# A change to a kernel

A Trainium2 kernel in Tile for eight cores. Each change is traced through the code before it is run; then its result is given, and at the end why.

## The inputs

From the reference program:

~~~python
kernel_name = 'mk_sandwich_d1_jaxref_r4_e679bc'
_drawn_inputs = setup_float32
def setup_float32(seed: int=0):
    np.random.seed(seed)
    _w = jnp.asarray
    def _L0_attn_setup():
        import jax, jax.numpy as jnp
        import numpy as np
        HIDDEN = 512
        N_HEADS = 16
        HEAD_DIM = HIDDEN // N_HEADS
        BATCH = 2
        SEQ = 512
        key = jax.random.key(0)
        ks = jax.random.split(key, 9)
        std = HIDDEN ** (-0.5)
        inp = {'hidden_states': jax.random.normal(ks[0], (BATCH, SEQ, HIDDEN), dtype=jnp.float32), 'q_w': jax.random.normal(ks[1], (HIDDEN, HIDDEN), dtype=jnp.float32) * std, 'k_w': jax.random.normal(ks[2], (HIDDEN, HIDDEN), dtype=jnp.float32) * std, 'v_w': jax.random.normal(ks[3], (HIDDEN, HIDDEN), dtype=jnp.float32) * std, 'o_w': jax.random.normal(ks[4], (HIDDEN, HIDDEN), dtype=jnp.float32) * std, 'q_b': jnp.zeros((HIDDEN,), dtype=jnp.float32), 'k_b': jnp.zeros((HIDDEN,), dtype=jnp.float32), 'v_b': jnp.zeros((HIDDEN,), dtype=jnp.float32), 'o_b': jnp.zeros((HIDDEN,), dtype=jnp.float32)}
        return inp
    _L0_attn_in = _L0_attn_setup()
    def _L0_ffn_setup():
        import jax, jax.numpy as jnp
        import numpy as np
        HIDDEN = 512
        INTER = 2048
        BATCH, LOCAL_SEQ = (2, 1024)
        key = jax.random.key(0)
        k1, k2, k3 = jax.random.split(key, 3)
        h_shard = jax.random.normal(k1, (BATCH, LOCAL_SEQ, HIDDEN), dtype=jnp.float32)
        w_gate_up = jax.random.normal(k2, (2 * INTER, HIDDEN), dtype=jnp.float32) * 0.02
        w_down = jax.random.normal(k3, (HIDDEN, INTER), dtype=jnp.float32) * 0.02
        return {'h_shard': h_shard, 'w_gate_up': w_gate_up, 'w_down': w_down}
    _L0_ffn_in = _L0_ffn_setup()
    _d = {'L0_attn_hidden_states': _L0_attn_in['hidden_states'], 'L0_attn_q_w': _L0_attn_in['q_w'], 'L0_attn_k_w': _L0_attn_in['k_w'], 'L0_attn_v_w': _L0_attn_in['v_w'], 'L0_attn_o_w': _L0_attn_in['o_w'], 'L0_attn_q_b': _L0_attn_in['q_b'], 'L0_attn_k_b': _L0_attn_in['k_b'], 'L0_attn_v_b': _L0_attn_in['v_b'], 'L0_attn_o_b': _L0_attn_in['o_b'], 'L0_ffn_w_gate_up': _L0_ffn_in['w_gate_up'], 'L0_ffn_w_down': _L0_ffn_in['w_down']}
    _x0 = _d['L0_attn_hidden_states']
    _d['L0_attn_hidden_states'] = jax.random.normal(jax.random.fold_in(jax.random.key(0), 1), (2, 1024, 512), dtype=_x0.dtype)
    del _x0
    return _d
def setup_float32(seed=0):
    import zlib
    import numpy as np
    out = dict(_drawn_inputs(seed))
    spreads = {'L0_attn_q_b': (0.0, 0.1),
     'L0_attn_k_b': (0.0, 0.1),
     'L0_attn_v_b': (0.0, 0.1),
     'L0_attn_o_b': (0.0, 0.1)}
    factors = {}
    for name, (base, spread) in spreads.items():
        noise = np.random.default_rng([zlib.crc32(name.encode()), seed]).standard_normal(out[name].shape)
        drawn = base * np.exp(spread * noise) if base else spread * noise
        out[name] = jnp.asarray(drawn.astype(out[name].dtype))
    for name, factor in factors.items():
        out[name] = (out[name] * factor).astype(out[name].dtype)
    return out
def setup_inputs():
    return {k: jnp.asarray(v).astype(jnp.bfloat16) for k, v in setup_float32(0).items()}
~~~

## The kernel

This version passes the check below.

~~~python
from concourse import mybir, bass
from concourse.libnrt import PhysicalAddress, get_dma_mask_from_physical, logical_to_physical_core_id
ET = mybir.EngineType
ALU = mybir.AluOpType
AF = mybir.ActivationFunctionType
BF = mybir.dt.bfloat16
F32 = mybir.dt.float32
EPS = 1e-5
SCALE = 1.0 / (32.0 ** 0.5)
GROUPS = [list(range(8))]
def input_shard_spec():
    r8 = ("core_a", "core_b", "hbm")
    j4 = ("core_b", "hbm")
    return {
        "L0_attn_hidden_states": ("core_a", None, None),
        "L0_attn_q_w": (j4, None),
        "L0_attn_k_w": (j4, None),
        "L0_attn_v_w": (j4, None),
        "L0_attn_q_b": (j4,),
        "L0_attn_k_b": (j4,),
        "L0_attn_v_b": (j4,),
        "L0_attn_o_w": (r8, None),
        "L0_ffn_w_gate_up": (r8, None),
        "L0_ffn_w_down": (None, r8),
    }
def peer_of(arm, rank):
    base = arm.logical - arm.logical % 8
    ph = logical_to_physical_core_id(base + rank, node_id_4=arm.node_id_4, trn_type="TRN2")
    return ph, PhysicalAddress.from_phys(ph)
def kernel(tc, ins, outs):
    nc = tc.nc
    x_in = ins["L0_attn_hidden_states"]
    out = outs[0]
    with (
        tc.sbuf_pool(name="const", bufs=1) as cp,
        tc.sbuf_pool(name="work", bufs=2) as wp,
        tc.sbuf_pool(name="pp", bufs=16) as ppool,
        tc.psum_pool(name="big", bufs=4) as big,
        tc.psum_pool(name="acc", bufs=1) as accp,
        tc.manual_schedule(),
    ):
        xt = cp.tile([128, 8, 512], BF, name="xt")
        xown = cp.tile([128, 2, 512], BF, name="xown")
        wq_raw = cp.tile([128, 3, 512], BF, name="wq_raw")
        o_raw = cp.tile([64, 512], BF, name="o_raw")
        gu_raw = cp.tile([128, 4, 512], BF, name="gu_raw")
        d_raw = cp.tile([128, 4, 256], BF, name="d_raw")
        qb = cp.tile([128, 1], BF, name="qb")
        kb = cp.tile([128, 1], BF, name="kb")
        qb32 = cp.tile([128, 1], F32, name="qb32")
        kb32 = cp.tile([128, 1], F32, name="kb32")
        vb = cp.tile([128, 128], BF, name="vb")
        ob = cp.tile([1, 512], BF, name="ob")
        ident = cp.tile([128, 128], BF, name="ident")
        trim = cp.tile([128, 128], BF, name="trim")
        ones = cp.tile([128, 128], BF, name="ones")
        onesj = cp.tile([128, 4, 32], BF, name="onesj")
        sel = cp.tile([128, 4, 4, 32], BF, name="sel")
        mhalf = cp.tile([128, 4], F32, name="mhalf")
        wqkvT = cp.tile([128, 3, 4, 128], BF, name="wqkvT")
        wa_snd = cp.tile([128, 256 + 1024], BF, name="wa_snd")
        wa = cp.tile([128, 8, 256 + 1024], BF, name="wa")
        wb_snd = cp.tile([128, 1024], BF, name="wb_snd")
        wbf = cp.tile([128, 8, 1024], BF, name="wbf")
        d_snd = cp.tile([128, 1024], BF, name="d_snd")
        wdf = cp.tile([128, 8, 1024], BF, name="wdf")
        o_snd = wa_snd[:, :256].rearrange("p (h c) -> p h c", h=4)
        wo = wa[:, :, :256].rearrange("p r (h c) -> p r h c", h=4)
        wgu = [w.rearrange("p r (q h c) -> p q r h c", q=2, h=4) for w in (wa[:, :, 256:], wbf[:])]
        wd = wdf[:].rearrange("p r (b h) -> p r b h", b=2)
        xnT = [cp.tile([128, 4, 4, 128], BF, name=f"xnT{t}") for t in range(2)]
        qT = [cp.tile([128, 512], BF, name=f"qT{t}") for t in range(2)]
        kT = [cp.tile([128, 512], BF, name=f"kT{t}") for t in range(2)]
        vv = [cp.tile([128, 4, 128], BF, name=f"vv{t}") for t in range(2)]
        at_snd = [cp.tile([128, 4, 128], BF, name=f"at_snd{t}") for t in range(2)]
        at_rcv = [cp.tile([128, 4, 128], BF, name=f"at_rcv{t}") for t in range(2)]
        fin = [[cp.tile([128, 256], BF, name=f"fin{t}{c}") for c in range(2)] for t in range(2)]
        fall = [[cp.tile([128, 8, 256], BF, name=f"fall{t}{c}") for c in range(2)] for t in range(2)]
        xv = x_in[0].rearrange("(n p) f -> p n f", p=128)
        guv = ins["L0_ffn_w_gate_up"].rearrange("(a p) h -> p a h", p=128)
        for n in range(4):
            nc.sync.dma_start(out=xt[:, n], in_=xv[:, n])
        for n in (0, 1):
            nc.sync.dma_start(out=wq_raw[:, n, :], in_=ins[f"L0_attn_{'qkv'[n]}_w"][:, :])
        nc.sync.dma_start(out=gu_raw[:, 0:2], in_=guv[:, 0:2])
        nc.sync.dma_start(out=o_raw[:], in_=ins["L0_attn_o_w"][:, :])
        nc.sync.dma_start(out=qb[:], in_=ins["L0_attn_q_b"].rearrange("(p o) -> p o", o=1))
        nc.sync.dma_start(out=kb[:], in_=ins["L0_attn_k_b"].rearrange("(p o) -> p o", o=1))
        nc.sync.dma_start(out=wq_raw[:, 2, :], in_=ins["L0_attn_v_w"][:, :])
        for n in (4, 6):
            nc.sync.dma_start(out=xt[:, n : n + 2], in_=xv[:, n : n + 2])
        nc.sync.dma_start(out=vb[:], in_=ins["L0_attn_v_b"].rearrange("(o f) -> o f", o=1).to_broadcast([128, 128]))
        nc.sync.dma_start(out=gu_raw[:, 2:4], in_=guv[:, 2:4])
        nc.sync.dma_start(out=d_raw[:], in_=ins["L0_ffn_w_down"].rearrange("(a p) i -> p a i", p=128))
        nc.sync.dma_start(out=ob[:], in_=ins["L0_attn_o_b"].rearrange("(o f) -> o f", o=1))
        pid = nc.sync.partition_id()
        xo = x_in[0].rearrange("(t k p) f -> k p t f", t=2, k=4, p=128)
        nc.sync.dma_start(out=xown[:], in_=xo[bass.ds(pid % 4, 1)].rearrange("k p t f -> p (k t) f"))
        nc.vector.memset(ones[:], 1.0)
        nc.vector.memset(mhalf[:], -0.5)
        nc.scalar.preload_act_table_set("exp_and_others")
        nc.gpsimd.memset(ident[:], 0.0)
        nc.gpsimd.affine_select(out=ident[:], in_=ident[:], compare_op=ALU.not_equal, fill=1.0, base=0, pattern=[[-1, 128]], channel_multiplier=1)
        nc.gpsimd.memset(trim[:], 1.0)
        nc.gpsimd.affine_select(out=trim[:], in_=trim[:], compare_op=ALU.is_ge, fill=0.0, base=0, pattern=[[1, 128]], channel_multiplier=-1)
        nc.gpsimd.memset(sel[:], 0.0)
        nc.gpsimd.affine_select(out=sel[:], in_=sel[:], compare_op=ALU.not_equal, fill=1.0, base=0, pattern=[[-1, 4], [-32, 4], [0, 32]], channel_multiplier=1)
        nc.gpsimd.memset(onesj[:], 0.0)
        for j in range(4):
            nc.gpsimd.memset(onesj[:].rearrange("p j (a b) -> p j a b", b=4)[:, j, :, j], 1.0)
        def warm_up(tile, n):
            for _ in range(n):
                nc.tensor.matmul(tile, ones[:], ones[:].unsqueeze(1).to_broadcast([128, 4, 128]), start=True, stop=True)
        def stats(src, tag):
            st = wp.tile([128, 6], F32, name=f"st_{tag}")
            mv = wp.tile([128, 2], F32, name=f"mv_{tag}")
            rs = wp.tile([128, 1], F32, name=f"rs_{tag}")
            ve = wp.tile([128, 1], F32, name=f"ve_{tag}")
            nc.vector.bn_stats(st[:], src)
            nc.vector.bn_aggr(mv[:], st[:])
            nc.vector.tensor_scalar(ve[:], mv[:, 1:2], EPS, None, ALU.add)
            nc.gpsimd.tensor_tensor(rs[:], ve[:], mhalf[:, 0:1], ALU.pow)
            return mv, rs
        def transposes(srcs, width, tag="big"):
            pt = (big if tag == "big" else accp).tile([128, 8, 128], BF, name="pt", tag=tag)
            for i, s in enumerate(srcs):
                nc.tensor.transpose(pt[:, i, :width], s, ident[: s.shape[0], : s.shape[0]])
            return pt[:, : len(srcs), :width]
        def exchange_attention(cc, t, sem):
            for arm in tc.SwitchCoreId([ET.Pool], n=128):
                r = arm.logical % 8
                tr = []
                for k in range(4):
                    _, pa = peer_of(arm, r // 4 * 4 + k)
                    tr.append(bass.RemoteDMATransfer(
                        dma_engine_mask=0xF << (4 * k), srcs=[at_snd[t][:, k]],
                        dsts=[bass.Dst(at_rcv[t][:, r % 4], rid=pa.rid, pnc=pa.pnc, write_sem=sem.sem)]))
                cc.remote_dma_fused(tr)
            cc.wait_inc(sem, 16, acquire=[at_rcv[t][:]])
        def to_rank0(cc, t, sems):
            for arm in tc.SwitchCoreId([ET.Pool], n=128):
                r = arm.logical % 8
                ph, pa = peer_of(arm, 0)
                mask = get_dma_mask_from_physical(int(arm) % 128, ph)
                for c in range(2):
                    cc.remote_dma_fused([bass.RemoteDMATransfer(
                        dma_engine_mask=mask, srcs=[fin[t][c][:]],
                        dsts=[bass.Dst(fall[t][c][:, r], rid=pa.rid, pnc=pa.pnc, write_sem=sems[c % len(sems)].sem)])])
                if r == 0:
                    n = sum(get_dma_mask_from_physical(peer_of(arm, q)[0], ph).bit_count() for q in range(8))
                    if len(sems) == 1:
                        cc.wait_inc(sems[0], 2 * n, acquire=[fall[t][0][:], fall[t][1][:]])
                    else:
                        for c in range(2):
                            cc.wait_inc(sems[c], n, acquire=[fall[t][c][:]])
        st0 = cp.tile([128, 8, 6], F32, name="st0")
        mv0 = cp.tile([128, 8, 2], F32, name="mv0")
        ve0 = cp.tile([128, 8], F32, name="ve0")
        rs0 = cp.tile([128, 8], F32, name="rs0")
        junk = cp.tile([128, 512], BF, name="junk")
        sums = cp.tile([128, 2, 2], F32, name="sums")
        msq = cp.tile([128, 2], F32, name="msq")
        xns = cp.tile([128, 8, 512], BF, name="xns")
        with tc.collective(replica_groups=GROUPS, shared_outs=[t[:] for t in (wa, wbf, wdf, *at_rcv, *fall[0], *fall[1])], sems=8) as cc:
            s_wa, s_at0, s_wb, s_wd, s_at1, *s_out = cc.sems
            wt = big.tile([128, 512], F32, name="wt", tag="big")
            warm_up(wt[:], 11)
            def ln0_sums(t):
                n = 4 * t + 3
                nc.scalar.activation(junk[:], xt[:, n, :], AF.Identity, accum_out=sums[:, 0, t : t + 1])
                nc.scalar.activation(junk[:], xt[:, n, :], AF.Square, accum_out=sums[:, 1, t : t + 1])
            def ln0_stats(n):
                nc.vector.bn_stats(st0[:, n, :], xt[:, n, :])
                nc.vector.bn_aggr(mv0[:, n, :], st0[:, n, :])
            def ln0_eps(a, b):
                nc.vector.tensor_scalar(ve0[:, a:b], mv0[:, a:b, 1], EPS, None, ALU.add)
            def ln0_small(t):
                n = 4 * t + 3
                nc.vector.tensor_scalar(mv0[:, n, 0:1], sums[:, 0, t : t + 1], 1.0 / 512, None, ALU.mult)
                nc.vector.tensor_tensor(msq[:, t : t + 1], mv0[:, n, 0:1], mv0[:, n, 0:1], ALU.mult)
                nc.vector.tensor_scalar(ve0[:, n : n + 1], sums[:, 1, t : t + 1], 1.0 / 512, EPS, ALU.mult, ALU.add)
                nc.vector.tensor_tensor(ve0[:, n : n + 1], ve0[:, n : n + 1], msq[:, t : t + 1], ALU.subtract)
            def ln0_pow(a, b):
                nc.gpsimd.tensor_tensor(rs0[:, a:b], ve0[:, a:b], mhalf[:, : b - a], ALU.pow)
            def ln0_apply(n):
                nc.vector.tensor_scalar(xns[:, n, :], xt[:, n, :], mv0[:, n, 0:1], rs0[:, n : n + 1], ALU.subtract, ALU.mult)
            def ln0_turn(n, tag, copy):
                pt = transposes([xns[:, n + j, 128 * i : 128 * i + 128] for j in range(2) for i in range(4)], 128, tag)
                copy(xnT[n // 4][:, n % 4 : n % 4 + 2].rearrange("p j h f -> p (j h) f"), pt)
            def attn_weight(i, tag, copy):
                copy(wqkvT[:, i], transposes([wq_raw[:, i, 128 * h : 128 * h + 128] for h in range(4)], 128, tag))
            def gate_up_weight(g, tag, copy):
                pt = transposes([gu_raw[:, 2 * g + q, 128 * h : 128 * h + 128] for q in range(2) for h in range(4)], 128, tag)
                copy((wb_snd[:] if g else wa_snd[:, 256:]).rearrange("p (q c) -> p q c", c=128), pt)
            def down_weight(tag):
                pt = transposes([d_raw[:, a, 128 * b : 128 * b + 128] for b in range(2) for a in range(4)], 128, tag)
                nc.vector.tensor_copy(d_snd[:].rearrange("p (a f) -> p a f", f=128), pt)
            def proj(i, t, tag, engine):
                pq = accp.tile([128, 512], F32, name=f"pq{i}", tag=tag)
                for h in range(4):
                    nc.tensor.matmul(pq[:], wqkvT[:, i, h, :], xnT[t][:, :, h, :], start=h == 0, stop=h == 3)
                dst, bias = ((qT, qb32), (kT, kb32))[i]
                if engine is nc.scalar:
                    nc.scalar.activation(dst[t][:], pq[:], AF.Identity, bias=bias[:])
                else:
                    nc.vector.tensor_scalar(dst[t][:], pq[:], bias[:], None, ALU.add)
            pvs = {}
            def val(t, js):
                if 0 in js:
                    pvs[t] = accp.tile([128, 4, 128], F32, name="pv", tag="po1")
                for j in js:
                    for h in range(4):
                        nc.tensor.matmul(pvs[t][:, j, :], xnT[t][:, j, h, :], wqkvT[:, 2, h, :], start=h == 0, stop=h == 3)
            def val_out(t):
                nc.vector.tensor_tensor(vv[t][:], pvs[t][:], vb[:].unsqueeze(1).to_broadcast([128, 4, 128]), ALU.add)
            steps = [(0, kts) for kts in ([0], [1], [2, 3])] + [(1, kts) for kts in ([0], [1], [2], [3], [4], [5], [6, 7])]
            accs = {}
            probs = {}
            def spans(step):
                t, kts = steps[step]
                at = 0
                for kt in kts:
                    j0 = max(0, kt - 4 * t)
                    w = 512 - 128 * j0
                    yield kt, j0, at, w
                    at += w
            def score(step, h):
                t, kts = steps[step]
                sc = big.tile([128, 512], F32, name="sc", tag="big")
                for kt, j0, at, w in spans(step):
                    nc.tensor.matmul(sc[:, at : at + w], kT[kt // 4][32 * h : 32 * h + 32, 128 * (kt % 4) : 128 * (kt % 4) + 128],
                                     qT[t][32 * h : 32 * h + 32, 128 * j0 :], start=True, stop=True)
                pt = ppool.tile([128, 512], BF, name="P")
                nc.scalar.activation(pt[:, : at + w], sc[:, : at + w], AF.Exp, scale=SCALE)
                probs[step, h] = pt
            def masks(step):
                t, kts = steps[step]
                for h in range(4):
                    for kt, j0, at, w in spans(step):
                        if kt >= 4 * t:
                            p = probs[step, h][:, at : at + 128]
                            if t:
                                nc.vector.tensor_tensor(p, p, trim[:], ALU.mult)
                            else:
                                nc.gpsimd.affine_select(out=p, in_=p, compare_op=ALU.is_ge, fill=0.0, base=0, pattern=[[1, 128]], channel_multiplier=-1)
            def values(step):
                t, kts = steps[step]
                if kts[0] == 0:
                    accs[t] = (accp.tile([128, 512], F32, name="po", tag=f"po{t}"), accp.tile([128, 128], F32, name="ps", tag=f"ps{t}"))
                po, ps = accs[t]
                for kt, j0, at, w in spans(step):
                    for h in range(4):
                        nc.tensor.matmul(po[32 * h : 32 * h + 32, 128 * j0 :], vv[kt // 4][:, kt % 4, 32 * h : 32 * h + 32], probs[step, h][:, at : at + w],
                                         start=kt == 0, stop=kt == 4 * t + 3)
            def row_sums(step):
                t, kts = steps[step]
                po, ps = accs[t]
                for kt, j0, at, w in spans(step):
                    for j in range(j0, 4):
                        for h in range(4):
                            nc.tensor.matmul(ps[32 * h : 32 * h + 32, :], onesj[:, j, :], probs[step, h][:, at + 128 * (j - j0) : at + 128 * (j - j0) + 128],
                                             start=kt == 0 and j == 0, stop=kt == 4 * t + 3 and j == 3)
            def attend(step, *between):
                for h in range(4):
                    score(step, h)
                    if h < len(between):
                        between[h]()
                masks(step)
            def skip():
                pass
            def pv(step):
                return lambda: values(step)
            def sums_of(step):
                return lambda: row_sums(step)
            def normalize(t):
                po, ps = accs[t]
                rec = wp.tile([128, 128], BF, name="rec")
                pc = wp.tile([128, 512], F32, name="pc")
                nc.scalar.copy(pc[:], po[:])
                with nc.allow_low_precision("probabilities are bf16"):
                    nc.vector.reciprocal(rec[:], ps[:])
                rb = big.tile([128, 4, 128], F32, name="rb", tag="big")
                for j in range(4):
                    nc.tensor.matmul(rb[:, j, :], sel[:, j].rearrange("p h d -> p (h d)"), rec[:], start=True, stop=True)
                nc.vector.tensor_tensor(at_snd[t][:].rearrange("p j f -> p (j f)"), pc[:], rb[:].rearrange("p j f -> p (j f)"), ALU.mult)
            mvx = cp.tile([128, 2, 2], F32, name="mvx")
            vxe = cp.tile([128, 2], F32, name="vxe")
            def own_stats():
                for t in range(2):
                    st = wp.tile([128, 6], F32, name="st_x")
                    nc.vector.bn_stats(st[:], xown[:, t, :])
                    nc.vector.bn_aggr(mvx[:, t, :], st[:])
                nc.vector.tensor_scalar(vxe[:], mvx[:, :, 1], EPS, None, ALU.add)
            def post_steps(t):
                po = accp.tile([128, 512], F32, name="pop", tag=f"po{t}")
                nc.tensor.matmul(po[:], ones[0:1, :], ob[:], start=True, stop=False)
                yield
                for k in range(4):
                    nc.tensor.matmul(po[:], at_rcv[t][:, k, :], wo[:, :, k, :], start=False, stop=k == 3)
                mv1, rs1 = stats(po[:], "b")
                cj = wp.tile([128, 512], F32, name="cj")
                cov = wp.tile([128, 1], F32, name="cov")
                nc.vector.scalar_tensor_tensor(cj[:], po[:], mv1[:, 0:1], xown[:, t, :], ALU.subtract, ALU.mult, accum_out=cov[:])
                nc.vector.tensor_scalar(cov[:], cov[:], 2.0 / 512, None, ALU.mult)
                yield
                ve = wp.tile([128, 1], F32, name="ve_c")
                rs2 = wp.tile([128, 1], F32, name="rs_c")
                nc.vector.scalar_tensor_tensor(ve[:], mv1[:, 1:2], rs1[:], cov[:], ALU.mult, ALU.add)
                nc.vector.scalar_tensor_tensor(ve[:], ve[:], rs1[:], vxe[:, t : t + 1], ALU.mult, ALU.add)
                nc.gpsimd.tensor_tensor(rs2[:], ve[:], mhalf[:, 0:1], ALU.pow)
                xr = wp.tile([128, 512], F32, name="xr")
                nc.vector.scalar_tensor_tensor(xr[:], po[:], rs1[:], xown[:, t, :], ALU.mult, ALU.add)
                c1 = wp.tile([128, 1], F32, name="c1")
                m2 = wp.tile([128, 1], F32, name="m2")
                nc.vector.tensor_tensor(c1[:], mv1[:, 0:1], rs1[:], ALU.mult)
                nc.vector.tensor_tensor(m2[:], c1[:], mvx[:, t, 0:1], ALU.add)
                yield
                xn = wp.tile([128, 512], BF, name="xn2")
                nc.vector.tensor_scalar(xn[:], xr[:], m2[:], rs2[:], ALU.subtract, ALU.mult)
                yield
                xn2T = wp.tile([128, 4, 128], BF, name="xn2T")
                pt = transposes([xn[:, 128 * i : 128 * i + 128] for i in range(4)], 128, f"ps{t}")
                nc.vector.tensor_copy(xn2T[:], pt)
                x1 = wp.tile([128, 512], F32, name="x1")
                nc.gpsimd.tensor_scalar(x1[:], xr[:], c1[:], None, ALU.subtract)
                yield x1, xn2T
            acts = {}
            def gate_up(t, xn2T, p):
                if p == 0:
                    acts[t] = wp.tile([128, 4, 4, 128], BF, name="act")
                gu = []
                for u in range(2):
                    pg = big.tile([128, 4, 128], F32, name="pg", tag="big")
                    for rr in range(4):
                        for h in range(4):
                            nc.tensor.matmul(pg[:, rr, :], wgu[p // 2][:, p % 2, 4 * u + rr, h, :], xn2T[:, h, :], start=h == 0, stop=h == 3)
                    gu.append(pg)
                sg = wp.tile([128, 4, 128], F32, name="sg")
                nc.scalar.activation(sg[:], gu[0][:], AF.Tanh, scale=0.5)
                hg = wp.tile([128, 4, 128], F32, name="hg")
                nc.vector.scalar_tensor_tensor(hg[:], sg[:], 1.0, gu[0][:], ALU.add, ALU.mult)
                nc.vector.scalar_tensor_tensor(acts[t][:, p], hg[:], 0.5, gu[1][:], ALU.mult, ALU.mult)
            def down(t, x1, between=lambda p: None):
                act = acts[t]
                pd = [accp.tile([128, 256], F32, name=f"pd{c}", tag=f"{n}{t}") for c, n in enumerate(("po", "ps"))]
                st = wp.tile([128, 2, 6], F32, name="st_d")
                for i, (ps_, c) in enumerate((((0, 1, 2), 0), ((0, 1, 2), 1), ((3,), 0), ((3,), 1))):
                    for p in ps_:
                        for rr in range(4):
                            it = 4 * rr + p
                            nc.tensor.matmul(pd[c][:], act[:, p, rr, :], wd[:, it // 2, it % 2, 256 * c : 256 * c + 256], start=p + rr == 0, stop=p + rr == 6)
                    if ps_ == (3,):
                        nc.vector.bn_stats(st[:, c, :], pd[c][:])
                    between(i)
                mv = wp.tile([128, 2], F32, name="mv_d")
                rs = wp.tile([128, 1], F32, name="rs_d")
                ve = wp.tile([128, 1], F32, name="ve_d")
                nc.vector.bn_aggr(mv[:], st[:].rearrange("p c s -> p (c s)"))
                nc.vector.tensor_scalar(ve[:], mv[:, 1:2], EPS, None, ALU.add)
                nc.gpsimd.tensor_tensor(rs[:], ve[:], mhalf[:, 0:1], ALU.pow)
                y = wp.tile([128, 2, 256], F32, name="y")
                for c in range(2):
                    nc.vector.tensor_scalar(y[:, c, :], pd[c][:], mv[:, 0:1], None, ALU.subtract)
                for c in range(2):
                    nc.vector.scalar_tensor_tensor(fin[t][c][:], y[:, c, :], rs[:], x1[:, 256 * c : 256 * c + 256], ALU.mult, ALU.add)
            ln0_stats(0)
            ln0_stats(1)
            ln0_eps(0, 2)
            ln0_pow(0, 2)
            ln0_sums(0)
            attn_weight(0, "po0", nc.scalar.copy)
            attn_weight(1, "ps0", nc.scalar.copy)
            gate_up_weight(0, "po1", nc.scalar.copy)
            ln0_stats(2)
            ln0_eps(2, 3)
            ln0_small(0)
            ln0_pow(2, 4)
            ln0_apply(0)
            ln0_apply(1)
            ln0_turn(0, "big", nc.scalar.copy)
            ln0_apply(2)
            ln0_apply(3)
            nc.vector.tensor_copy(o_snd, transposes([o_raw[:, 128 * h : 128 * h + 128] for h in range(4)], 64, "ps1"))
            cc.remote_dma_broadcast_einops(wa[:], wa_snd[:], remote_sem=s_wa, repeat="R p f -> S p R f")
            cc.wait_inc(s_wa, 16, acquire=[wa[:]])
            ln0_turn(2, "big", nc.vector.tensor_copy)
            nc.vector.tensor_copy(qb32[:], qb[:])
            nc.vector.tensor_copy(kb32[:], kb[:])
            attn_weight(2, "ps1", nc.vector.tensor_copy)
            ln0_sums(1)
            proj(0, 0, "po0", nc.scalar)
            proj(1, 0, "ps0", nc.scalar)
            ln0_stats(4)
            ln0_stats(5)
            ln0_stats(6)
            ln0_eps(4, 7)
            ln0_small(1)
            ln0_pow(4, 8)
            val(0, (0, 1, 2))
            for n in range(4, 8):
                ln0_apply(n)
            attend(0)
            val(0, (3,))
            ln0_turn(4, "ps0", nc.vector.tensor_copy)
            attend(1)
            ln0_turn(6, "po0", nc.vector.tensor_copy)
            val_out(0)
            attend(2)
            proj(0, 1, "ps1", nc.vector)
            values(0)
            row_sums(0)
            values(1)
            row_sums(1)
            def finish0():
                values(2)
                row_sums(2)
                normalize(0)
            def weights():
                gate_up_weight(1, "ps0", nc.vector.tensor_copy)
            attend(3, skip, finish0)
            exchange_attention(cc, 0, s_at0)
            proj(1, 1, "ps1", nc.vector)
            weights()
            cc.remote_dma_broadcast_einops(wbf[:], wb_snd[:], remote_sem=s_wb, repeat="R p f -> S p R f")
            cc.wait_inc(s_wb, 16, acquire=[wbf[:]])
            val(1, (0, 1, 2, 3))
            val_out(1)
            own_stats()
            attend(4)
            values(3)
            row_sums(3)
            down_weight("ps0")
            cc.remote_dma_broadcast_einops(wdf[:], d_snd[:], remote_sem=s_wd, repeat="R p f -> S p R f")
            cc.wait_inc(s_wd, 16, acquire=[wdf[:]])
            post = post_steps(0)
            next(post)
            attend(5, skip, pv(4), skip, sums_of(4))
            next(post)
            attend(6, skip, pv(5), skip, sums_of(5))
            next(post)
            next(post)
            attend(7, skip, pv(6), skip, sums_of(6))
            state0 = next(post)
            attend(8, skip, pv(7), skip, sums_of(7))
            gate_up(0, state0[1], 0)
            attend(9, skip, pv(8), skip, sums_of(8))
            gate_up(0, state0[1], 1)
            values(9)
            row_sums(9)
            normalize(1)
            exchange_attention(cc, 1, s_at1)
            gate_up(0, state0[1], 2)
            gate_up(0, state0[1], 3)
            post = post_steps(1)
            made = []
            def during(p):
                made.append(next(post))
                if p == 2:
                    made.append(next(post))
            down(0, state0[0], between=during)
            to_rank0(cc, 0, s_out[:1])
            for p in range(4):
                gate_up(1, made[-1][1], p)
            down(1, made[-1][0])
            to_rank0(cc, 1, s_out[1:])
        ov = out.rearrange("b (t j p) (c f) -> t c b p j f", t=2, j=4, p=128, c=2)
        for t in range(2):
            with tc.If(pid == 0):
                for c in range(2):
                    for b in range(2):
                        nc.sync.dma_start(out=ov[t, c, b], in_=fall[t][c][:, 4 * b : 4 * b + 4])
~~~

## The check

Each version is built for the chip and then run in the instruction-level simulator with its race detector on. The run must end, and the outputs must be finite and agree with the reference within bounds. A version can fail by a data race, a semaphore race, a deadlock, NaN or inf, wrong values, a read of memory that it has not written, or a refusal by the build. The simulator fills memory that was never written with NaN and refuses most reads of bytes that still belong to an earlier tile. Tile gives a tile its slot at its first write; tiles of one tag take their slots in the order in which the code first writes them, while other ready work may be reordered; a deadlock over slots is found when the kernel is built.

## Change 1, to the kernel above

~~~diff
--- before.py
+++ after.py
@@ -207,7 +207,7 @@
             pvs = {}
             def val(t, js):
                 if 0 in js:
-                    pvs[t] = accp.tile([128, 4, 128], F32, name="pv", tag="po1")
+                    pvs[t] = accp.tile([128, 4, 128], F32, name="pv", tag=("po1", "ps0")[t])
                 for j in js:
                     for h in range(4):
                         nc.tensor.matmul(pvs[t][:, j, :], xnT[t][:, j, h, :], wqkvT[:, 2, h, :], start=h == 0, stop=h == 3)
@@ -263,22 +263,22 @@
             def attend(step, *between):
                 for h in range(4):
                     score(step, h)
-                    if h < len(between):
-                        between[h]()
+                    for call in between[h] if h < len(between) else ():
+                        call()
                 masks(step)
-            def skip():
-                pass
-            def pv(step):
-                return lambda: values(step)
-            def sums_of(step):
-                return lambda: row_sums(step)
-            def normalize(t):
+            def do(f, *args):
+                return lambda: f(*args)
+            recs = {}
+            def invert(t):
                 po, ps = accs[t]
                 rec = wp.tile([128, 128], BF, name="rec")
                 pc = wp.tile([128, 512], F32, name="pc")
                 nc.scalar.copy(pc[:], po[:])
                 with nc.allow_low_precision("probabilities are bf16"):
                     nc.vector.reciprocal(rec[:], ps[:])
+                recs[t] = rec, pc
+            def normalize(t):
+                rec, pc = recs[t]
                 rb = big.tile([128, 4, 128], F32, name="rb", tag="big")
                 for j in range(4):
                     nc.tensor.matmul(rb[:, j, :], sel[:, j].rearrange("p h d -> p (h d)"), rec[:], start=True, stop=True)
@@ -392,61 +392,52 @@
             proj(1, 0, "ps0", nc.scalar)
             ln0_stats(4)
             ln0_stats(5)
+            ln0_eps(4, 6)
+            ln0_pow(4, 6)
             ln0_stats(6)
-            ln0_eps(4, 7)
+            ln0_eps(6, 7)
             ln0_small(1)
-            ln0_pow(4, 8)
+            ln0_pow(6, 8)
             val(0, (0, 1, 2))
             for n in range(4, 8):
                 ln0_apply(n)
-            attend(0)
-            val(0, (3,))
-            ln0_turn(4, "ps0", nc.vector.tensor_copy)
-            attend(1)
+            attend(0, [do(ln0_turn, 4, "ps0", nc.vector.tensor_copy)], [], [do(val, 0, (3,))])
             ln0_turn(6, "po0", nc.vector.tensor_copy)
             val_out(0)
-            attend(2)
-            proj(0, 1, "ps1", nc.vector)
-            values(0)
-            row_sums(0)
-            values(1)
-            row_sums(1)
-            def finish0():
-                values(2)
-                row_sums(2)
-                normalize(0)
-            def weights():
-                gate_up_weight(1, "ps0", nc.vector.tensor_copy)
-            attend(3, skip, finish0)
+            attend(1)
+            attend(2, [], [], [do(proj, 0, 1, "ps1", nc.vector)])
+            own_stats()
+            for step in (0, 1):
+                values(step)
+                row_sums(step)
+            attend(3, [], [do(values, 2), do(row_sums, 2), do(invert, 0)])
+            attend(4, [], [do(normalize, 0)], [], [do(proj, 1, 1, "ps1", nc.vector)])
             exchange_attention(cc, 0, s_at0)
-            proj(1, 1, "ps1", nc.vector)
-            weights()
+            attend(5, [do(gate_up_weight, 1, "ps0", nc.vector.tensor_copy)], [], [do(values, 3), do(row_sums, 3)])
             cc.remote_dma_broadcast_einops(wbf[:], wb_snd[:], remote_sem=s_wb, repeat="R p f -> S p R f")
             cc.wait_inc(s_wb, 16, acquire=[wbf[:]])
-            val(1, (0, 1, 2, 3))
-            val_out(1)
-            own_stats()
-            attend(4)
-            values(3)
-            row_sums(3)
-            down_weight("ps0")
+            post = post_steps(0)
+            next(post)
+            made = []
+            def step_post():
+                made.append(next(post))
+            attend(6, [], [step_post], [do(val, 1, (0, 1, 2, 3)), do(val_out, 1)])
+            attend(7, [do(values, 4), do(row_sums, 4)], [], [do(down_weight, "ps0")], [do(values, 5), do(row_sums, 5)])
             cc.remote_dma_broadcast_einops(wdf[:], d_snd[:], remote_sem=s_wd, repeat="R p f -> S p R f")
             cc.wait_inc(s_wd, 16, acquire=[wdf[:]])
-            post = post_steps(0)
-            next(post)
-            attend(5, skip, pv(4), skip, sums_of(4))
-            next(post)
-            attend(6, skip, pv(5), skip, sums_of(5))
-            next(post)
-            next(post)
-            attend(7, skip, pv(6), skip, sums_of(6))
-            state0 = next(post)
-            attend(8, skip, pv(7), skip, sums_of(7))
+            step_post()
+            step_post()
+            attend(8, [], [do(values, 6), do(row_sums, 6)])
+            step_post()
+            state0 = made[-1]
+            attend(9, [do(values, 7), do(row_sums, 7)])
             gate_up(0, state0[1], 0)
-            attend(9, skip, pv(8), skip, sums_of(8))
-            gate_up(0, state0[1], 1)
+            values(8)
+            row_sums(8)
             values(9)
             row_sums(9)
+            invert(1)
+            gate_up(0, state0[1], 1)
             normalize(1)
             exchange_attention(cc, 1, s_at1)
             gate_up(0, state0[1], 2)
@@ -454,9 +445,10 @@
             post = post_steps(1)
             made = []
             def during(p):
-                made.append(next(post))
-                if p == 2:
+                if p < 3:
                     made.append(next(post))
+            made.append(next(post))
+            made.append(next(post))
             down(0, state0[0], between=during)
             to_rank0(cc, 0, s_out[:1])
             for p in range(4):
~~~

### Trace

1. Hunks in order.
   - `val`: the tag for t=1 moves from "po1" to "ps0" (PSUM, `accp`, one slot per tag).
   - `attend`: `between` entries become lists of calls. `skip`, `pv` and `sums_of` go; `do` arrives.
   - `normalize` splits into `invert` (reads po and ps, writes `rec` and `pc`) and `normalize` (matmuls into `rb`, writes `at_snd`).
   - LN0: eps and pow for 4..7 become (4,6) and (6,7)/(6,8).
   - Main order: `ln0_turn`, `val`, `proj`, `own_stats`, `values`, `row_sums`, `gate_up_weight(1)`, `down_weight` and the steps of `post_steps(0)` move. The collectives keep their semaphores.
   - Tail: `invert(1)` precedes `gate_up(0, ..., 1)`. Two `next(post)` calls run before `down(0, ...)`, and `during` advances only for p < 3.

2. LN0. `ln0_eps(4, 6)` writes ve0[4:6] from mv0 of `ln0_stats(4)` and `(5)`, then `ln0_pow(4, 6)` uses `mhalf[:, : 2]`. `ln0_eps(6, 7)` writes column 6, `ln0_small(1)` writes column 7 (n = 7), and `ln0_pow(6, 8)` reads both. Columns 4..7 of rs0 are written before `ln0_apply(4..7)`.

3. Tag "ps0", bank by bank. The order of tiles is `attn_weight(1)`, `proj(1, 0)`, `ln0_turn(4)` (first list of attend(0)), ps of t=0 (`row_sums(0)` to `row_sums(2)`), `gate_up_weight(1)` (attend(5) h=0), `val(1)` (attend(6) h=2), `down_weight` (attend(7) h=2), the transposes of post 0 (after attend(8)), and pd1 of `down(0)`. Is any still read when the next is written? The t=0 ps is last read by `nc.vector.reciprocal(rec[:], ps[:])` in `invert(0)`, attend(3) h=1, two steps before `gate_up_weight(1)`. `val_out(1)` follows `val(1)` in one list. Every transpose has its copy next to it. No wait points backwards.

4. Tag "po0": `attn_weight(0)`, `proj(0, 0)`, `ln0_turn(6)` after attend(0), po of t=0 from `values(0)`, then `pop`, first written at `next(post)` after attend(5). `invert(0)` does `nc.scalar.copy(pc[:], po[:])` in attend(3). `pop` is last read by `xr` in the third post step, long before `down(0)`.

5. Tags "po1" and "ps1". po1: `gate_up_weight(0)`, `val(0)` (`val_out(0)` after attend(0)), po of t=1 from `values(3)` in attend(5), then post 1. Could the old placement of `val(1)` on po1 collide with the open t=1 accumulation? It now runs at attend(6), after `values(3)`, but on ps0, so the tag change is what keeps po1 whole. ps1: o transposes, `attn_weight(2)`, `proj(0, 1)` in attend(2), `proj(1, 1)` in attend(4) h=3, then `row_sums(3)` in attend(5). Both projections are evacuated inside `proj`. The t=1 po and ps are released by `invert(1)`, before post 1 writes po1 and ps1.

6. "P" has 16 slots, four per step, so attend(s) needs the probabilities of step s-4 consumed.
   - attend(4) needs step 0: `values(0)`, `row_sums(0)` come before attend(3).
   - attend(6) needs step 2, consumed in attend(3).
   - attend(7) needs step 3, consumed in attend(5) h=2; its own first list comes after its score(7, 0) and is not needed for that.
   - attend(8) needs step 4: attend(7) h=0. attend(9) needs step 5: attend(7) h=3.
   No slot cycle forms.

7. Reads against writers. attend(3) uses qT[1]: `proj(0, 1)` ran in attend(2), after both `ln0_turn(4)` and `(6)`. attend(7) is step 7, kt=4, and reads kT[1] from `proj(1, 1)` in attend(4). `values(7)` reads vv[1] in attend(9); `val_out(1)` ran in attend(6). `values(0)` reads vv[0] after `val_out(0)`, with j=3 filled in attend(0) h=2. `masks` for steps 7, 8, 9 run at the end of their attend, before `values` of them. vxe and mvx are written by `own_stats` after attend(2), before any post step.

8. Generator counts. post 0: `next` after attend(5) (step 1), attend(6) (2), two `step_post` after attend(7) (3, 4), one after attend(8) (5, yielding x1 and xn2T), so `made[-1]` is the pair. post 1: two before `down`, then p = 0, 1, 2 give steps 3, 4, 5. `made[-1][0]` and `[1]` are x1 and xn2T. `step_post` sees later rebinding of `made` but is not called again. No removed helper is still referenced.

9. Can the Pool queue and the collectives stall each other? The order on every core is wa, at0, wb, wd, at1. The wb source comes from attend(5) h=0 and depends on `gu_raw` and the transpose slot. Post step 2 has its pow behind the wb wait, but nothing feeding wb waits on that pow. d_snd comes from attend(7), needing PE past the `at_rcv[0]` matmuls; those need each peer's `normalize(0)` only. The third step's pow sits behind the wd wait, and no wd sender needs it. The waits run forward.

10. Accumulation bits. Does back-to-back `next(post)` for t=1 put K=1 and K=128 matmuls into one bank dangerously? The K=1 matmul starts at row 0 and the K=128 one covers every row, so they share row group 0 rather than sitting in separate row tiles. The tensor engine page of the Trainium skill states that matmuls start and end in program order, so the bias write precedes the adds. `start=True` is only on the first. In `val(1)`, four j groups run one after another in one bank, so each start clears bits of finished groups only.

11. `rec` and `pc` have two tiles for two uses. `rb` takes one "big" slot in attend(4), where score tiles are freed by Exp. Between `invert(1)` and `normalize(1)`, `gate_up(0, ..., 1)` takes two "big" slots, released by its own vector operations. SBUF tiles do not grow.

12. Weighing. The riskiest new access is `val(1)` writing ps0 while po1 holds the open t=1 accumulation; `tag=("po1", "ps0")[t]` closes it, with the `gate_up_weight(1)` copy ahead and `val_out(1)` directly behind. No fault was met, so a pass is expected.

Verdict before the run: it passes the check (chance of passing: 90 in 100).

### Result

The version passed the check.

## Why change 1 passed

A near version deadlocked:

~~~text
concourse.bass_interp.DeadlockException: Deadlock detected!
Tile pv_764 (needed by I-765, InstMatmult from kernel.py::213) is waiting for a slot of tag 'po1' of pool 'acc' (bufs=1); all of that tag's slots are held by po_706.
If the tiles on a line above must be live at the same time, raise bufs= for their tag or give some of them another tag.
Core 0, ins I-766, InstMatmult from kernel.py::213 deadlocked waiting for instruction I-765, InstMatmult from kernel.py::213 to start in instruction I-766
Core 0, ins I-767, InstMatmult from kernel.py::213 deadlocked waiting for instruction I-766, InstMatmult from kernel.py::213 to start in instruction I-767
[cut]
~~~

From that version to this one:

~~~diff
--- before.py
+++ after.py
@@ -208,5 +208,5 @@
             def val(t, js):
                 if 0 in js:
-                    pvs[t] = accp.tile([128, 4, 128], F32, name="pv", tag="po1")
+                    pvs[t] = accp.tile([128, 4, 128], F32, name="pv", tag=("po1", "ps0")[t])
                 for j in js:
                     for h in range(4):
~~~

The change moves `val(1)` from before `attend(4)` to attend(6), after `values(3)`. `values(3)` is step (1, [0]), so it first writes the t=1 `po` with `tag=f"po{t}"`, that is "po1". That tile stays open through `values(9)` and is last read by `invert(1)`. `accp` has `bufs=1`, so tag "po1" has one slot for all that time.

The near version kept `tag="po1"` for `pv`. Its message says `pv_764` waits for a slot of tag 'po1' held by `po_706`. Only `values` names a tile "po", and only for t=1 does it give that tile the tag "po1", so `po_706` is the t=1 accumulator. It cannot be released before `values(7)` to `values(9)`, which read vv[1], and `val_out(1)` writes vv[1] from that same `pv`. The scheduler cannot break the circle by reordering, because tiles of one tag are first written in the order of the code.

`tag=("po1", "ps0")[t]` sends the t=1 tile to "ps0". There the t=0 `ps` was last read by `reciprocal` in `invert(0)` in attend(3), `gate_up_weight(1)` in attend(5) is copied out at once, and `val_out(1)` empties `pv` before `down_weight` in attend(7). The deciding rule, that a tag's only slot must be released before its next tile is written, is in the message and the code.

The trace in hindsight. Step 5 decides it, with step 3: po1 is held by the open t=1 accumulation and ps0 is free. Step 5 calls the danger a collision; the near run shows it is a wait for the slot.

Step 9 is false in its model: "Post step 2 has its pow behind the wb wait". By default `cc.wait_inc` executes nothing and holds no engine; later accesses to the `acquire=` buffers wait, and the pow touches none. The same holds for "the third step's pow sits behind the wd wait". Its conclusion survives. Its "only" for the `at_rcv[0]` matmuls is also too strong: they read `wo`, a view of `wa`, so they need the wa broadcast as well, which comes earlier.

Step 6 lists attend(4) and attend(6) to attend(9) but omits attend(5), which needs step 1, consumed before attend(3). The pass settles the slot and generator doubts; nothing is run on a chip.

To carry over. When a PSUM tile is moved later in a kernel with one slot per tag, list which tile holds that tag at the new place, and whether that tile's release depends on the moved one.
